# A change to a kernel

A Trainium2 kernel in raw Bass. Each change is traced through the code before it is run; then its result is given, and at the end why.

## The inputs

From the reference program:

~~~python
kernel_name = 'mk_flamingo_gated_d2_seqx_r4_47b527'
~~~

The reference program's inputs, by name, type and shape:

~~~text
x: float32 [16, 128, 512]
ctx_2048: float32 [16, 128, 512]
mask_BxS2_bk0: bool [16, 128]
g_xattn: float32 [2]
g_ffn: float32 [2]
L0_xattn_norm_w: float32 [512]
L0_xattn_wq: float32 [512, 512]
L0_xattn_wk: float32 [512, 512]
L0_xattn_wv: float32 [512, 512]
L0_xattn_wo: float32 [512, 512]
L0_xattn_wg: float32 [512, 512]
L0_ffn_weight: float32 [512, 512]
L0_ffn_bias: float32 [512]
L1_ffn_gate_w: float32 [16, 512]
L1_ffn_expert_bias: float32 [16]
L1_ffn_w1: float32 [16, 512, 352]
L1_ffn_w2: float32 [16, 352, 512]
L1_ffn_w3: float32 [16, 512, 352]
L1_ffn_sw1: float32 [512, 704]
L1_ffn_sw2: float32 [704, 512]
L1_ffn_sw3: float32 [512, 704]
~~~

## The kernel

This version passes the check below. Parts that the changes do not touch are left out, as marked.

~~~python
from contextlib import ExitStack
import concourse.bass as bass
from concourse import mybir
ALU = mybir.AluOpType
ACT = mybir.ActivationFunctionType
AX = mybir.AxisListType
F32 = mybir.dt.float32
F32R = mybir.dt.float32r
BF16 = mybir.dt.bfloat16
U8 = mybir.dt.uint8
U32 = mybir.dt.uint32
I32 = mybir.dt.int32
P = 128
NB, S, D = 16, 128, 512
KC = D // P
GB = 4
NG = NB // GB
GT = GB * S
NH, HD = 16, 32
HQ = P // HD
# ... lines 21 to 24 left out
E, I, TOPK = 16, 352, 4
EG, TOPG = 4, 2
T_ALL = NB * S
NT = T_ALL * TOPK // P + E
PADS = P
NSH = 2
UT = 4
TRIPS = NT // UT
SCALE_STEPS = 11
IC = [P, P, I - 2 * P]
RAW = 2 * KC * I + 3 * D
# ... lines 36 to 41 stand in the diff
    return pe.matmul(out, lhs(1), rhs(0), start=False, stop=last)
def program(nc, x, ctx_in, mask, g_x, g_f, norm_w, wq, wk, wv, wo, wg, fw, fb,
            gate_w, ebias, w1, w2, w3, sw1, sw2, sw3, out):
    with ExitStack() as top:
        def sb(name, shape, dt=F32):
            return top.enter_context(nc.sbuf_tensor(name, shape, dt))
        X = sb("X", [P, NB, D])
        bst = sb("bst", [P, NB, 6])
        mean = sb("mean", [P, NB])
        rstd = sb("rstd", [P, NB])
# ... lines 52 to 55 left out
        onesF = sb("onesF", [P, P])
        onesB = sb("onesB", [P, P], BF16)
# ... lines 58 to 63 stand in the diff
            parts[f"passed_{e}"] = top.enter_context(nc.semaphore(f"passed_{e}"))
        attention_and_ternary(nc, parts, x, g_x, g_f, fw, fb, ctx_in, mask, norm_w, wq, wk, wv, wo, wg, sw1, sw2, sw3)
        experts(nc, parts, gate_w, ebias, w1, w2, w3, sw1, sw2, sw3, out)
def row_scale(dve, c, done, tiles, eps):
    t, bst, mean = c["tmp16"][:, :, tiles], c["bst"][:, tiles, :], c["mean"][:, tiles]
# ... lines 69 to 83 left out
def shift(dve, c, tiles):
    mean = c["mean"][:, tiles]
    return dve.scalar_tensor_tensor(out=mean, in0=mean, scalar=-1.0, in1=c["rstd"][:, tiles], op0=ALU.mult, op1=ALU.mult)
def row_power(pool, c, done, tiles, powered):
    pool.wait_ge(done, 7)
    pool.tensor_tensor(c["rstd"][:, tiles], c["tmp16"][:, 4, tiles], c["nhalf"][:, tiles], ALU.pow).then_inc(powered, 1)
def attention_and_ternary(nc, c, x, g_x, g_f, fw, fb, ctx_in, mask, norm_w, wq, wk, wv, wo, wg, sw1, sw2, sw3):
    X, identF = c["X"], c["identF"]
    with ExitStack() as st:
        def sb(name, shape, dt=F32):
            return st.enter_context(nc.sbuf_tensor(name, shape, dt))
        def sem(name):
# ... lines 96 to 102 stand in the diff
        mrow = sb("mrow", [P, GB, S], BF16)
        mask_g = sb("mask_g", [P, GB, S], U8)
        CT = sb("CT", [P, 2, D])
        xn = sb("xn", [P, 2, D])
        with ExitStack() as shortly:
            sraw = shortly.enter_context(nc.sbuf_tensor("shared_raw", [P, P + RAW], F32))
        xT = sb("xT", [P, 2, 2, KC, 2 * S], F32R)
# ... lines 110 to 115 stand in the diff
        pT = sb("pT", [P, 2, HQ, S])
        mx, neg = sb("mx", [P, 2, HQ]), sb("neg", [P, 2, HQ])
        sums, some, rec = sb("sums", [P, 2, NH]), sb("some", [P, 2, NH]), sb("rec", [P, 2, NH])
        o = sb("o", [P, D])
# ... lines 120 to 125 left out
        uT = sb("fuT", [P, D], BF16)
# ... lines 127 to 136 left out
        aCX = [CT[:, n, :] for n in range(2)] + [qT[:, 0, :, :].rearrange("p k t -> p (k t)")[:, n * D:(n + 1) * D] for n in range(2)]
# ... lines 138 to 140 left out
        T, M, SC = bank("T", 2), bank("M", 2), bank("SC", 2)
# ... lines 142 to 151 left out
        NU, NH2 = NB * HQ, 2 * NB
        TILED = ("xT", "cT", "v", "g", "rc", "bc", "on", "oT", "oP", "st", "sf", "sx", "nm", "mk", "u", "uT", "fm")
        def steps(text, g):
            out = []
            for word in text.split():
                if word == "sw":
                    out.append((word, 0))
                    continue
                kind, *nums = word.split(".")
                nums = [int(n) if n.lstrip("-").isdigit() else n for n in nums]
                if kind in TILED:
                    nums[0] += GB * g
                    if not 0 <= nums[0] < NB:
                        continue
                elif kind in ("q", "k"):
                    nums[0] += 2 * g
                    if nums[0] >= NB // 2:
                        continue
                elif kind in ("Sa", "Sb", "pv"):
                    nums[0] += 2 * GB * g
                    if nums[0] >= NH2:
                        continue
                elif kind in ("sm", "pT"):
                    nums[0] += NQ * g
                    if nums[0] >= NU:
                        continue
                elif kind in ("ra", "rb", "rd"):
                    nums[0] += 2 * g
                    if not 0 <= nums[0] < NB // 2:
                        continue
                    nums[0] += FIRST
                elif kind in ("xa", "xb", "xd"):
                    kind = "r" + kind[1]
                out.append((kind, *nums))
            return out
# ... lines 187 to 191 left out
        plan = steps(start, 0)
# ... lines 193 to 206 left out
        plan += steps(
# ... lines 208 to 211 left out
            "sf.-1 v.2 bc.1 pv.3 on.1 oT.1 pT.8 ta.0 tb.0 g.2 Sa.5 pT.9 Sb.5 sm.10 sm.11 tc.0 an.0 qh.0 ks.0 "
            "oP.1 st.0 pv.4 g.3 pT.10 Sa.6 pT.11 rc.2 Sb.6 sm.12 sm.13 an.1 qh.1 ks.1 "
            "bc.2 pv.5 on.2 oT.2 st.1 pT.12 v.3 Sa.7 pT.13 Sb.7 sm.14 sm.15 ra.0 "
            "oP.2 rb.0 pv.6 pT.14 rc.3 aS.0.0 pT.15 aT.0 rd.0 bc.3 pv.7 on.3 oT.3 u.0 aS.0.1 ag.0.0 aT.1 aS.0.2 ag.0.1 "
# ... lines 216 to 222 stand in the diff
            text = [between.get(m, "")]
            if m + 3 < MS:
# ... lines 225 to 229 left out
            if n == 2 and 1 <= b + 1 < NB and b:
                text += [f"aT.{b + 1}"]
            text += [f"ap.{b}.{n}" if n < KC - 1 else f"aO.{b}"]
            if n == KC - 1 and b + 2 < NB:
                text += [f"qh.{b + 2} ks.{b + 2}"]
# ... lines 235 to 243 stand in the diff
        order = {}
        for kinds in ((k,) for k in {s[0] for s in plan}):
            order[kinds] = {s: i + 1 for i, s in enumerate([s for s in plan if s[0] in kinds])}
        for kinds in (SPLIT, T_KINDS, BY_ACT, BY_DVE, M_KINDS, X_UPD, STATS, PV):
            order[kinds] = {s: i + 1 for i, s in enumerate([s for s in plan if s[0] in kinds])}
        def at(kinds, s):
            return order[kinds].get(s, 0)
        def up_to(kinds, sub, n):
            return len([s for s in list(order[kinds])[:max(n, 0)] if s[0] in sub])
        def wait(eng, sem_, n):
            if n > 0:
                eng.wait_ge(sem_, n)
        w_in = {n: sem(f"w_in_{n}") for n in ORDER}
        g_in, nw_in, mask_in, mg_in, b_in, c_in, f_in = (sem(n) for n in (
            "g_in", "nw_in", "mask_in", "mg_in", "b_in", "c_in", "f_in"))
        x_in = [sem(f"x_in{q}") for q in range(NG)]
        zeroed, consts, gates_bc, tg_ready, hg_ready, b_ready = (sem(n) for n in (
            "zeroed", "consts", "gates_bc", "tg_ready", "hg_ready", "b_ready"))
        m_ready, m_tr, m_col = sem("m_ready"), sem("m_tr"), sem("m_col")
        w_tr, w_hi, w_lo = sem("w_tr"), sem("w_hi"), sem("w_lo")
        seen, scales, powered, x_norm, mrow_ready = (sem(n) for n in ("seen", "scales", "powered", "x_norm", "mrow_ready"))
        t_fill, t_hi, t_lo, m_fill, m_act, m_dve = (sem(n) for n in ("t_fill", "t_hi", "t_lo", "m_fill", "m_act", "m_dve"))
        s_half, s_fill, s_out, p_exp, pv = (sem(n) for n in ("s_half", "s_fill", "s_out", "p_exp", "pv"))
        o_norm, r_out, o_hi, o_lo = (sem(n) for n in ("o_norm", "r_out", "o_hi", "o_lo"))
        added, biased, q_step, f_step, some_ok = (sem(n) for n in ("added", "biased", "q_step", "f_step", "some_ok"))
# ... lines 269 to 274 stand in the diff
            return (j // 2 * 2 + r % 2) * HQ + r // 2 * 2 + j % 2
        def summed(eng, m):
# ... lines 277 to 281 left out
        def projected(eng, n, t):
            eng.wait_ge(m_fill, at(M_KINDS, (n, t, KC - 1) if n in "qk" else (n, t)))
        with nc.Block() as block:
            @block.sync
            def _(sp):
# ... lines 287 to 313 left out
                sp.dma_start(brow[:, :], fb.rearrange("(a n) -> a n", a=1).to_broadcast([P, D])).then_inc(b_in, 16)
                for q, n in ((1, "k"), (2, "q"), (3, "v")):
                    sp.wait_ge(w_tr, KC * (ORDER.index(n) + 1))
                    load_x(q)
                for s in plan:
                    if s[0] == "cx":
                        b = s[1]
                        if b < 2:
                            sp.wait_ge(t_fill, at(T_KINDS, ("cT", NB - 2 + b)))
                        elif b < GB:
                            sp.wait_ge(s_fill, 4 * (NB - 2))
                        else:
# ... lines 326 to 331 stand in the diff
                        projected(sp, "k", NB // 2 - 1)
# ... lines 333 to 337 left out
                    elif s[0] == "cT" and s[1] % 2 and s[1] + 1 < NB:
                        sp.wait_ge(t_fill, at(T_KINDS, s))
# ... lines 340 to 347 left out
            def _(pool):
# ... lines 349 to 361 left out
                def power(i, second):
                    t, nh = c["tmp16"][:, :, scaled[i]], c["nhalf"][:, scaled[i]]
                    src, dst = (6, 5) if second else (4, 3)
# ... lines 365 to 375 left out
                        pool.tensor_tensor(c["rstd"][:, tiles], c["tmp16"][:, 4, tiles], c["nhalf"][:, tiles], ALU.pow)\
# ... lines 377 to 404 left out
            def _(pe):
# ... lines 406 to 419 left out
                def transposes(s, tf):
                    kind, t, bk = s[0], s[1], T[(tf - 1) % 2]
                    if kind == "ft":
                        for k in range(KC):
# ... lines 424 to 430 stand in the diff
                    i.then_inc(t_fill, 1)
# ... lines 432 to 456 left out
                for s in plan:
# ... lines 458 to 460 left out
                    elif kind in T_KINDS:
                        tf = at(T_KINDS, s)
                        wait(pe, t_hi, tf - 2)
# ... lines 464 to 469 stand in the diff
                            pe.wait_ge(c_in, 16 * (t // 2 + 1))
                        elif kind == "pT":
                            pe.wait_ge(p_exp, t + 1)
                        elif kind == "uT":
# ... lines 474 to 478 left out
                    elif kind == "aS":
# ... lines 480 to 482 left out
                        if m < 2:
                            pe.wait_ge(p_exp, NU - 1 + m)
# ... lines 485 to 574 left out
            def _(act):
# ... lines 576 to 579 left out
                for s in plan:
# ... lines 581 to 587 left out
                    elif kind in T_KINDS:
                        tf = at(T_KINDS, s)
                        src = T[(tf - 1) % 2][:, :]
                        act.wait_ge(t_fill, tf)
                        if kind == "aT":
                            if t < 2:
                                projected(act, "v", NB - 1)
# ... lines 595 to 600 stand in the diff
                            dst = (xT if kind == "xT" else cT)[:, t // 2 % 2, 0, :, t % 2 * S:(t % 2 + 1) * S]
                            act.activation(dst, src.rearrange("p (k t) -> p k t", k=KC), ACT.Copy).then_inc(t_hi, 1)
                        elif kind == "pT":
                            wait(act, pv, at(PV, ("pv", t // 2 - 1)))
                            act.activation(pT[:, t % 2, :, :].rearrange("p j m -> p (j m)"), src, ACT.Copy).then_inc(t_hi, 1)
                        elif kind == "uT":
                            wait(act, m_fill, at(M_KINDS, ("fm", t - 1)))
                            if t == 0:
                                act.wait_ge(t_fill, at(T_KINDS, ("ft", KC - 1)))
                            act.activation(uT[:, :], src, ACT.Copy, bias=-ROUND).then_inc(t_hi, 1)
                        else:
                            act.activation(wT[:, :, t * P:(t + 1) * P],
                                           src.bitcast(BF16)[:, 0:D].rearrange("p (k n) -> p k n", k=KC), ACT.Copy)\
                                .then_inc(t_hi, 1)
                    elif kind in BY_ACT:
                        mf = at(M_KINDS, s)
                        src = M[(mf - 1) % 2][:, :]
                        act.wait_ge(m_fill, mf)
                        if kind == "g":
                            wait(act, m_dve, at(BY_DVE, ("oP", t - 2)))
                            act.activation(gs[:, t % 2, :], src, ACT.Tanh, scale=0.5).then_inc(m_act, 1)
                        elif kind == "fg":
                            act.activation(grow[:, t * P:(t + 1) * P], src[:, 0:P], ACT.Copy, scale=c["tg"][:, 2:3])\
                                .then_inc(m_act, 1)
                        else:
# ... lines 626 to 631 stand in the diff
                            act.wait_ge(t_fill, at(T_KINDS, ("xT", NB - 2 + t)))
                        else:
                            act.wait_ge(aq_lo, t - 1)
                        act.activation(axn[:, t % 2, :], X[:, t, :], ACT.Identity, scale=c["rstd"][:, t:t + 1],
                                       bias=c["mean"][:, t:t + 1]).then_inc(a_norm, 1)
                    elif kind == "qh":
# ... lines 638 to 642 left out
                        act.activation(aq[:, t % 2, 0, :], axn[:, t % 2, :], ACT.Copy).then_inc(aq_hi, 1)
# ... lines 644 to 651 left out
                    elif kind == "sm":
# ... lines 653 to 657 left out
                        for slot in range(HQ):
                            at_ = t % HQ * HQ + slot
                            i = act.activation(pr[:, t % 2, slot, :], SC[t % 2][:, slot * S:(slot + 1) * S], ACT.Exp, scale=SCALE0,
                                               bias=neg[:, t % 2, slot:slot + 1], accum_out=sums[:, t // HQ % 2, at_:at_ + 1])
# ... lines 662 to 671 left out
            def _(dve):
# ... lines 673 to 676 left out
                def scale_a(i):
                    tiles = scaled[i]
                    t, bst = c["tmp16"][:, :, tiles], c["bst"][:, tiles, :]
                    mean, diff, squares, var, r1 = c["mean"][:, tiles], t[:, 0, :], t[:, 1, :], t[:, 2, :], t[:, 3, :]
# ... lines 681 to 698 left out
                    scale_step(i, 11, dve.tensor_tensor(c["rstd"][:, scaled[i]], t[:, 3, :], t[:, 5, :], ALU.mult))
                def scale_c(i):
                    tiles, n = fresh[i], A_STEPS * i
                    t, bst, mean = c["tmp16"][:, :, tiles], c["bst"][:, tiles, :], c["mean"][:, tiles]
# ... lines 703 to 720 left out
                    step(1, dve.tensor_scalar(u[:, :], X[:, t, :], c["mean"][:, t:t + 1], c["rstd"][:, t:t + 1],
                                              ALU.subtract, ALU.mult))
# ... lines 723 to 751 left out
                for s in plan:
# ... lines 753 to 770 left out
                    elif kind == "ag":
                        n, m = s[2], KC * t + s[2]
                        dve.wait_ge(as_hi, m + 1)
                        dve.tensor_tensor(as_[:, n, 1, :], asg[:, n, :], as_[:, n, 0, :].bitcast(F32), ALU.subtract).then_inc(as_lo, 1)
                    elif kind == "aO":
# ... lines 776 to 778 left out
                        dve.scalar_tensor_tensor(out=X[:, t, :], in0=M[(mf - 1) % 2][:, :], scalar=c["tg"][:, 1:2], in1=X[:, t, :],
                                                 op0=ALU.mult, op1=ALU.add).then_inc(m_dve, 1)
                        dve.wait_ge(m_dve, at(BY_DVE, s))
                        dve.bn_stats(c["bst"][:, t, :], X[:, t, :]).then_inc(a_seen, 1)
                    elif kind == "aT":
                        tf = at(T_KINDS, s)
# ... lines 785 to 790 stand in the diff
                        a = xT if kind == "xT" else cT
                        hi_, lo_ = (a[:, t // 2 % 2, h, :, t % 2 * S:(t % 2 + 1) * S] for h in range(2))
                        dve.tensor_tensor(lo_, T[(tf - 1) % 2][:, :].rearrange("p (k t) -> p k t", k=KC), hi_.bitcast(F32),
                                          ALU.subtract).then_inc(t_lo, 1)
                    elif kind in STATS:
                        if kind == "sx":
                            dve.wait_ge(x_in[t // GB], 16)
                        else:
                            dve.wait_ge(added, at(X_UPD, ("oP" if kind == "st" else "fm", t)))
                        dve.bn_stats(c["bst"][:, t, :], X[:, t, :]).then_inc(seen, 1)
# ... lines 801 to 810 left out
                        dve.tensor_scalar(xn[:, t % 2, :], X[:, t, :], c["mean"][:, t:t + 1], c["rstd"][:, t:t + 1],
                                          ALU.subtract, ALU.mult).then_inc(x_norm, 1)
# ... lines 813 to 848 left out
                    elif kind == "rc":
                        dve.wait_ge(p_exp, HQ * t + HQ)
                        wait(dve, pv, at(PV, ("bc", t - 2)))
# ... lines 852 to 854 left out
                    elif kind == "on":
                        dve.wait_ge(pv, at(PV, ("pv", 2 * t + 1)))
                        dve.wait_ge(r_out, t + 1)
                        dve.tensor_tensor(o[:, :], O[:, :], o[:, :], ALU.mult).then_inc(o_norm, 1)
                    elif kind == "oT":
                        hi_, lo_ = (oT[:, h, :, :].rearrange("p k t -> p (k t)") for h in range(2))
# ... lines 861 to 867 stand in the diff
        m = dict(meta=sb("m_meta", [1, META], I32),
                 pos=sb("m_pos", [P, NB, 8]), vals=sb("m_vals", [P, NB, TOPK, 3]), rows_d=rows_d, out_rows=out.rearrange("b p d -> (b p) d"),
                 stored=st.enter_context(nc.semaphore("stored")),
                 first=sb("m_first", [P, 2, D]), g_in=[st.enter_context(nc.semaphore(f"g_in{b}")) for b in range(UT)],
# ... lines 872 to 898 left out
def routing_and_shared_expert(nc, c, m, gate_w, ebias, w1, w2, w3, sw1, sw2, sw3):
    X = c["X"]
    with ExitStack() as st:
        def sb(name, shape, dt=F32):
            return st.enter_context(nc.sbuf_tensor(name, shape, dt))
        def sem(name):
            return st.enter_context(nc.semaphore(name))
        def bank(name, n):
            return [st.enter_context(nc.psum_tensor(f"{name}{i}", [P, 512], F32)) for i in range(n)]
        XT = sb("XT", [P, NG, 2, KC, GT], F32R)
        r13, r2 = raw13(m, slice(0, 1)), raw2(m, slice(0, 1))
        r1, r3 = r13[:, :, 0, :], r13[:, :, 1, :]
        W1, W3, W2 = [m["W13"][:, :, :, 0, :]], [m["W13"][:, :, :, 1, :]], [m["W2"][:, :, :, :]]
        sl = m["first"]
        h = sb("eh", [P, 1, D])
        hT = sb("ehT", [P, 2, 3, GT], F32R)
        A, B, Y = bank("eA", 2), bank("eB", 2), bank("eY", 2)
        T = Y
        L, CP = bank("eL", 1)[0], bank("eC", 1)[0]
# ... lines 918 to 920 left out
        gwT = sb("egwT", [P, KC, 2, E], F32R)
# ... lines 922 to 941 left out
        tri, bias = sb("r_tri", [P, EG, EG]), sb("r_bias", [P, E])
# ... lines 943 to 950 left out
        NX = 4
        with ExitStack() as shortly:
            before_w1, before_w3, before_w2 = (shortly.enter_context(nc.sbuf_tensor(f"before_{n}", [P, w], F32))[:, :]
                                               for n, w in (("w1", 2 * KC * I), ("w3", 2 * KC * I), ("w2", 6 * D)))
# ... lines 955 to 961 stand in the diff
            early[:, n * NB * E:(n + 1) * NB * E].rearrange("p (t e) -> p t e", t=NB) for n in range(6))
        early = early[:, 6 * NB * E:]
        top8 = early[:, 0:NB * 8].rearrange("p (t n) -> p t n", t=NB)
        grp = early[:, NB * 8:NB * 20].rearrange("p (n t g) -> p n t g", n=3, t=NB)
# ... lines 966 to 968 left out
        early = before_w2
# ... lines 970 to 974 left out
        (g_in, scales, powered, tri_ok, gt, g_hi, g_lo, bias_ps, normed, t_fill, t_hi, t_lo, logits, sig, routed,
         iotas, counted, sel_ok, meta_ok, pads_in) = (
            sem(f"e_{n}") for n in ("g_in", "scales", "powered", "tri", "gt", "g_hi", "g_lo", "bias_ps", "normed",
                                    "t_fill", "t_hi", "t_lo", "logits", "sig", "routed", "iotas", "counted", "sel_ok",
# ... lines 979 to 985 stand in the diff
        spare_ok, spot_set, spare_ps = (sem(f"e_{n}") for n in ("spare_ok", "spot_set", "spare_ps"))
        tab_a_set, tab_b_set, tab_used = (sem(f"e_{n}") for n in ("tab_a_set", "tab_b_set", "tab_used"))
        NU = NSH * NG
        ab_fill, a_out, b_out, h_hi, h_lo, y_fill, y_out = (sem(f"e{n}") for n in (
# ... lines 990 to 997 stand in the diff
        def part(b, n):
            q1, q3, q2 = (r1, r3, r2) if b else c["shared_raw"]
            raw, dst, pp, ks = ((q1, W1[b], P, slice(0, KC)), (q3, W3[b], P, slice(0, KC)), (q2, W2[b], P, slice(0, 2)),
                                (q2, W2[b], IC[2], slice(2, 3)))[n]
            return raw[0:pp, ks, :], dst[0:pp, 0, ks, :], dst[0:pp, 1, ks, :]
        def wait(eng, s_, n):
            if n > 0:
                eng.wait_ge(s_, n)
        with nc.Block() as block:
            @block.sync
            def _(sp):
                def load_second():
                    b = 1
                    cols = slice(b * I, (b + 1) * I)
                    sp.dma_start(r1[:, :, :], sw1[:, cols].rearrange("(k p) i -> p k i", p=P)).then_inc(w13_in, 16)
                    sp.dma_start(r3[:, :, :], sw3[:, cols].rearrange("(k p) i -> p k i", p=P)).then_inc(w13_in, 16)
                    sp.dma_start(r2[:, 0:2, :], sw2[b * I:b * I + 2 * P, :].rearrange("(k p) i -> p k i", p=P)).then_inc(w2_in, 16)
# ... lines 1015 to 1022 stand in the diff
                load_second()
# ... lines 1024 to 1028 left out
                sp.wait_ge(ab_fill, 3 * (NG + 2))
# ... lines 1030 to 1040 left out
            def _(pool):
# ... lines 1042 to 1084 left out
                for b in range(NX):
                    pool.wait_ge(row_out[b], 16 * NB // NX)
                for b in range(2):
                    pool.wait_ge(b_out, 3 * NU - 1 + b)
                    gather(pool, m, b)
            @block.tensor
            def _(pe):
                def gate():
                    pe.wait_ge(g_in, 32)
                    for k in range(KC):
                        i = pe.transpose(G[:, k * E:(k + 1) * E], gw[:, k * P:(k + 1) * P], c["identF"][0:E, 0:E])
# ... lines 1096 to 1102 stand in the diff
                    else:
                        pe.wait_ge(lg_out, g)
                    for k in range(KC):
                        pe.matmul(L[0:2 * E, :], gwT[:, k, :, :].rearrange("p h e -> p (h e)"), XT[:, g, 0, k, :],
                                  start=k == 0, stop=False)
                        i = pe.matmul(L[0:E, :], gwT[:, k, 0, :], XT[:, g, 1, k, :], start=False, stop=k == KC - 1)
                    i.then_inc(lg_fill, 1)
                def logit_rows(g):
                    pe.wait_ge(lg_out, g + 1)
                    for t in range(g * GB, (g + 1) * GB):
                        i = pe.matmul(LR[:, t * E:(t + 1) * E], lgT[:, t % GB * P:(t % GB + 1) * P], fold, start=True, stop=True)
                    i.then_inc(logits, 1)
                def hidden(q, halves=(0, 1)):
                    u, ch = q // 3, q % 3
                    b, gr = u // NG, u % NG
# ... lines 1118 to 1124 stand in the diff
                        for k in range(KC):
                            x_ = mm3(pe, bk[0:IC[ch], :], lambda j: W_[:, j, k, cols],
                                     lambda j: XT[:, gr, j, k, :], k == 0, k == KC - 1)
                    if 1 in halves:
                        x_.then_inc(ab_fill, 1)
                def outer(u):
                    b = u // NG
                    pe.wait_ge(w_lo, PARTS * (b + 1))
                    if u == NU - 1:
# ... lines 1134 to 1184 left out
                def counts():
                    pe.wait_ge(sel_ok, 1)
                    pe.wait_ge(tri_ok, 4)
# ... lines 1188 to 1205 stand in the diff
                        logit_rows(t // GB - 1)
                logit(NG - 1)
                hidden(3)
# ... lines 1209 to 1225 left out
            def _(act):
                def split_hi(b, n):
                    raw, hi, _ = part(b, n)
                    if b:
                        act.wait_ge(w13_in if n < 2 else w2_in, 32)
                    else:
                        act.wait_ge(c["sw13_in"] if n < 2 else c["sw2_in"], 32)
                    act.activation(hi, raw, ACT.Copy).then_inc(w_hi, 1)
                def logits_out(g):
                    act.wait_ge(lg_fill, g + 1)
                    wait(act, logits, g)
                    act.activation(lgT, L[0:2 * E, :], ACT.Copy).then_inc(lg_out, 1)
                def gated(q):
# ... lines 1239 to 1244 left out
                    act.activation(hT[0:n, 0, q % 3, :], h[0:n, 0, :], ACT.Copy).then_inc(h_hi, 1)
                def norm(t):
# ... lines 1247 to 1270 stand in the diff
                        logits_out(t // GB - 1)
                    if t % GB == GB - 1 and t > GB:
                        gated(t // GB - 1)
                logits_out(NG - 1)
                act.wait_ge(logits, NG)
                act.activation(s, LR.rearrange("p (t e) -> p t e", t=NB), ACT.Sigmoid).then_inc(sig, 1)
                for q in range(3, 3 * NU):
                    gated(q)
                    if q == SPLIT_AT[0]:
                        act.wait_ge(pads_in, 16)
                        for b in range(NX):
                            act.wait_ge(row_out[b], 16 * NB // NX)
# ... lines 1283 to 1294 left out
            def _(dve):
# ... lines 1296 to 1306 left out
                gm, gr, gs = grp[:, 0, :, :], grp[:, 1, :, :], grp[:, 2, :, :]
# ... lines 1308 to 1396 left out
                def table_rows():
                    top = m["pos"][:, :, 0:TOPK]
# ... lines 1399 to 1481 left out
                def split_lo(n, b=1):
                    raw, hi, lo = part(b, n)
                    dve.wait_ge(w_hi, PARTS * b + n + 1)
                    dve.tensor_tensor(lo, raw, hi.bitcast(F32), ALU.subtract).then_inc(w_lo, 1)
                def gated(q):
# ... lines 1487 to 1489 left out
                    dve.tensor_tensor(h[0:n, 0, :], B[q % 2][0:n, :], sl[0:n, q % 2, :], ALU.mult).then_inc(b_out, 1)
# ... lines 1491 to 1514 stand in the diff
                        gated(t // GB - 1)
# ... lines 1516 to 1557 left out
def expert_tiles(nc, c, m, w1, w2, w3):
    identF = c["identF"]
    with ExitStack() as st:
        def sb(name, shape, dt=F32):
            return st.enter_context(nc.sbuf_tensor(name, shape, dt))
        def sem(name):
            return st.enter_context(nc.semaphore(name))
        def bank(name, n):
            return [st.enter_context(nc.psum_tensor(f"{name}{i}", [P, 512], F32)) for i in range(n)]
# ... lines 1567 to 1572 left out
        xT = sb("t_xT", [P, 2, 2, KC, P], F32R)
# ... lines 1574 to 1587 left out
        with nc.Block() as block:
# ... lines 1589 to 1699 left out
            def _(act):
# ... lines 1701 to 1705 left out
                def y_out(b):
                    act.activation(ys[:, (b - 1) % UT, :], Y[(b - 1) % 2][:, :], ACT.Copy,
                                   scale=wcol[:, (b - 1) % UT:(b - 1) % UT + 1]).then_inc(y_evac, 1)
# ... lines 1709 to 1819 left out
~~~

## The check

Each version is built for the chip and then run in the instruction-level simulator with its race detector on. The run must end, and the outputs must be finite and agree with the reference within bounds. A version can fail by a data race, a semaphore race, a deadlock, NaN or inf, wrong values, a read of memory that it has not written, or a refusal by the build. The simulator fills memory that was never written with NaN and refuses most reads of bytes that still belong to an earlier tile.

## Change 1, to the kernel above

~~~diff
--- before.py
+++ after.py
@@ -36,6 +36,7 @@
 AT_FIRST, AT_NEXT, AT_PLACE, AT_USE = 0, NT + 1, 2 * NT + 1, 3 * NT + 2
 AT_ONE, AT_TWO, AT_TRIPS = AT_USE + TRIPS, AT_USE + TRIPS + 1, AT_USE + TRIPS + 2
 META = AT_TRIPS + 1
+EARLY, XT_PAD, ROWS_PAD = 2, 2560, 432
 def mm3(pe, out, lhs, rhs, first, last):
     pe.matmul(out, lhs(0), rhs(0), start=first, stop=False)
     pe.matmul(out, lhs(0), rhs(1), start=False, stop=False)
@@ -58,6 +59,8 @@
         tg = sb("tg", [P, 4])
         parts = dict(X=X, bst=bst, mean=mean, rstd=rstd, tmp16=tmp16, identF=identF, identB=identB, onesF=onesF,
                      onesB=onesB, nhalf=nhalf, tg=tg)
+        parts["rows_d"] = nc.dram_tensor("rows_d", [T_ALL + PADS, D], F32, kind="Internal").ap()
+        parts["row_out"] = [top.enter_context(nc.semaphore(f"row_out{b}")) for b in range(GB)]
         for n in ("sw13_in", "sw2_in"):
             parts[n] = top.enter_context(nc.semaphore(n))
         for e in ("pool", "sp", "dve", "act"):
@@ -96,7 +99,11 @@
             return st.enter_context(nc.semaphore(name))
         def bank(name, n):
             return [st.enter_context(nc.psum_tensor(f"{name}{i}", [P, 512], F32)) for i in range(n)]
-        W = {n: sb(f"W{n}", [P, 2, KC, D], F32R) for n in "kqvgo"}
+        W = {n: sb(f"W{n}", [P, 2, KC, D], F32R) for n in "kqv"}
+        with ExitStack() as shortly:
+            xt0 = shortly.enter_context(nc.sbuf_tensor("columns_first", [P, XT_PAD + 2 * KC * GT], F32R))[:, XT_PAD:]
+        XT0 = xt0.rearrange("p (h k t) -> p h k t", h=2, k=KC)
+        W.update({n: sb(f"W{n}", [P, 2, KC, D], F32R) for n in "go"})
         nw = sb("nw", [P, KC])
         hg = sb("hg", [P, 1])
         mcol = sb("mcol", [P, NB])
@@ -110,6 +117,9 @@
         cT = sb("cT", [P, 2, 2, KC, 2 * S], F32R)
         qT = sb("qT", [P, 2, KC, 2 * S])
         kT = sb("kT", [P, 2, KC, 2 * S])
+        with ExitStack() as shortly:
+            rows = shortly.enter_context(nc.sbuf_tensor("rows_first", [P, ROWS_PAD + GB * D], F32))[:, ROWS_PAD:]
+        rows = c["rows"] = rows.rearrange("p (b d) -> p b d", b=GB)
         va = sb("va", [P, NH, HD])
         gs = sb("gs", [P, 2, D])
         pr = sb("pr", [P, 2, HQ, S])
@@ -216,7 +226,8 @@
             "oP.3 uT.0 u.1 fm.0 ", NG - 1)
         between = {2: "uT.-3", 3: "sf.-4", 4: "fm.-3 st.-2", 6: "st.-1", 8: "ra.-1 sf.-3", 10: "rb.-1", 12: "rd.-1 u.-2", 17: "uT.-2",
                    18: "u.-1", 20: "fm.-2", 23: "uT.-1", 25: "sf.-2", 26: "fm.-1", 28: "sw", 30: "sf.-1", 32: "ta.1", 34: "tb.1", 36: "tc.1",
-                   44: "ta.2", 48: "tb.2", 50: "tc.2", 52: "ta.3", 56: "tb.3", 58: "tc.3"}
+                   44: "ta.2", 48: "tb.2", 50: "tc.2", 52: "ta.3", 54: "rn.0", 56: "tb.3 rn.1", 58: "tc.3", 60: "rT.0",
+                   62: "rT.1"}
         MS = NB * KC
         for m in range(MS):
             b, n = m // KC, m % KC
@@ -235,9 +246,10 @@
             if n == KC - 1 and b + GB < NB:
                 text += [f"cx.{b + GB}"]
             plan += steps(" ".join(text), NG)
+        plan += steps("rn.2 rn.3", NG)
         fresh = [slice(0, 3 * GB), slice(3 * GB, NB), slice(0, 2 * GB), slice(2 * GB, 3 * GB)]
         scaled = [slice(0, GB), slice(GB, 2 * GB), slice(2 * GB, NB)] + [slice(2 * p, 2 * p + 2) for p in range(NB // 2)]
-        SPLIT, T_KINDS = ("xT", "cT", "aT"), ("xT", "cT", "aT", "pT", "uT", "ft")
+        SPLIT, T_KINDS = ("xT", "cT", "aT", "rT"), ("xT", "cT", "aT", "rT", "pT", "uT", "ft")
         BY_ACT, BY_DVE = ("q", "k", "g", "fg"), ("v", "oP", "fm", "aO")
         M_KINDS, X_UPD, STATS = BY_ACT + BY_DVE, ("oP", "fm"), ("sx", "st", "sf")
         PV = ("pv", "bc")
@@ -269,6 +281,7 @@
         ac_in = [sem(f"ac_in{n}") for n in range(GB)]
         a_norm, aq_hi, ak_hi, aq_lo, as_fill, as_hi, as_lo, as_used, a_scales, a_powered, a_seen, a_shift = (sem(n) for n in (
             "a_norm", "aq_hi", "ak_hi", "aq_lo", "as_fill", "as_hi", "as_lo", "as_used", "a_scales", "a_powered", "a_seen", "a_shift"))
+        row_ready = sem("row_ready")
         U_STEPS, F_STEPS, A_STEPS = 6, 8, 7
         RING = SC + [O, REC]
         def col_of(j, r):
@@ -326,6 +339,9 @@
                             sp.wait_ge(t_fill, at(T_KINDS, ("aT", b - GB)))
                             sp.wait_ge(aq_lo, b - GB + 1)
                         sp.dma_start(aCX[b % GB], ctx_in[b]).then_inc(ac_in[b % GB], 16)
+                    elif s[0] == "rn":
+                        sp.wait_ge(row_ready, s[1] + 1)
+                        sp.dma_start(c["rows_d"][s[1] * P:(s[1] + 1) * P, :], rows[:, s[1], :]).then_inc(c["row_out"][s[1]], 16)
                     elif s[0] == "sw":
                         projected(sp, "g", NB - 1)
                         projected(sp, "v", NB - 1)
@@ -424,7 +440,7 @@
                             i = pe.transpose(bk[:, :].bitcast(BF16)[:, k * P:(k + 1) * P], uT[:, k * P:(k + 1) * P],
                                              c["identB"][:, :])
                     else:
-                        src = {"aT": lambda k: aCX[t % GB][:, k * P:(k + 1) * P], "xT": lambda k: xn[:, t % 2, k * P:(k + 1) * P], "cT": lambda k: CT[:, t % 2, k * P:(k + 1) * P],
+                        src = {"rT": lambda k: rows[:, t, k * P:(k + 1) * P], "aT": lambda k: aCX[t % GB][:, k * P:(k + 1) * P], "xT": lambda k: xn[:, t % 2, k * P:(k + 1) * P], "cT": lambda k: CT[:, t % 2, k * P:(k + 1) * P],
                                "pT": lambda k: pr[:, t % 2, k, :], "uT": lambda k: u[:, k * P:(k + 1) * P]}[kind]
                         for k in range(KC):
                             i = pe.transpose(bk[:, k * P:(k + 1) * P], src(k), identF[:, :])
@@ -464,6 +480,8 @@
                         wait(pe, t_lo, up_to(T_KINDS, SPLIT, tf - 2))
                         if kind == "xT":
                             pe.wait_ge(x_norm, t + 1)
+                        elif kind == "rT":
+                            pe.wait_ge(row_ready, t + 1)
                         elif kind == "aT":
                             pe.wait_ge(ac_in[t % GB], 16 * (t // GB + 1))
                         elif kind == "cT":
@@ -595,6 +613,11 @@
                             else:
                                 summed(act, KC * (t - 2) + KC - 1)
                             act.activation(avT[:, t % 2, 0, :], src, ACT.Copy).then_inc(t_hi, 1)
+                        elif kind == "rT":
+                            projected(act, "g", NB - 1)
+                            projected(act, "oP", NB - 1)
+                            act.activation(XT0[:, 0, :, t * P:(t + 1) * P], src.rearrange("p (k n) -> p k n", k=KC), ACT.Copy)\
+                                .then_inc(t_hi, 1)
                         elif kind in SPLIT:
                             wait(act, m_fill, max(at(M_KINDS, (n, b)) for n in "gv" for b in (t // 2 * 2 - 4, t // 2 * 2 - 3)))
                             wait(act, m_fill, max(at(M_KINDS, (n, t // 2 - 2, KC - 1)) for n in "qk"))
@@ -626,6 +649,13 @@
                             wait(act, s_out, 8 * (2 * t - 2))
                             act.activation((qT if kind == "q" else kT)[:, t % 2, s[2], :], src[:, 0:2 * S], ACT.Copy)\
                                 .then_inc(m_act, 1)
+                    elif kind == "rn":
+                        act.wait_ge(a_shift, 3)
+                        act.wait_ge(m_dve, at(BY_DVE, ("oP", NB - 1)))
+                        act.wait_ge(t_fill, at(T_KINDS, ("pT", NU - 1)))
+                        act.wait_ge(pv, at(PV, ("pv", NH2 - 1)))
+                        act.activation(rows[:, t, :], X[:, t, :], ACT.Identity, scale=c["rstd"][:, t:t + 1],
+                                       bias=c["mean"][:, t:t + 1]).then_inc(row_ready, 1)
                     elif kind == "an":
                         act.wait_ge(a_shift, 1 if t < fresh[0].stop else 2)
                         if t < 2:
@@ -785,6 +815,11 @@
                         dve.wait_ge(t_hi, tf)
                         dve.tensor_tensor(avT[:, t % 2, 1, :], T[(tf - 1) % 2][:, :], avT[:, t % 2, 0, :].bitcast(F32), ALU.subtract)\
                             .then_inc(t_lo, 1)
+                    elif kind == "rT":
+                        tf = at(T_KINDS, s)
+                        dve.wait_ge(t_hi, tf)
+                        dve.tensor_tensor(XT0[:, 1, :, t * P:(t + 1) * P], T[(tf - 1) % 2][:, :].rearrange("p (k n) -> p k n", k=KC),
+                                          XT0[:, 0, :, t * P:(t + 1) * P].bitcast(F32), ALU.subtract).then_inc(t_lo, 1)
                     elif kind in SPLIT:
                         tf = at(T_KINDS, s)
                         dve.wait_ge(t_hi, tf)
@@ -861,7 +896,7 @@
                         dve.wait_ge(o_hi, t + 1)
                         dve.tensor_tensor(lo_, o[:, :], hi_.bitcast(F32), ALU.subtract).then_inc(o_lo, 1)
 def experts(nc, c, gate_w, ebias, w1, w2, w3, sw1, sw2, sw3, out):
-    rows_d = nc.dram_tensor("rows_d", [T_ALL + PADS, D], F32, kind="Internal").ap()
+    rows_d = c["rows_d"]
     with ExitStack() as st:
         def sb(name, shape, dt=F32):
             return st.enter_context(nc.sbuf_tensor(name, shape, dt))
@@ -955,7 +990,7 @@
         for W_, n, k, w in ((W1, "W1", KC, I), (W3, "W3", KC, I), (W2, "W2", 3, D)):
             W_.append(sb(f"e{n}1", [P, 2, k, w], F32R))
         early = before_w1
-        xn = early[:, 0:NX * D].rearrange("p (b d) -> p b d", b=NX)
+        xn = c["rows"]
         zrow = early[:, NX * D:(NX + 1) * D]
         early = before_w3
         above, same, before0, before1, s, sel = (
@@ -979,7 +1014,7 @@
                                     "meta_ok", "pads_in"))
         shifted = sem("e_shifted")
         meta_ps = sem("e_meta_ps")
-        row_out = [sem(f"e_row_out{b}") for b in range(NX)]
+        row_out = c["row_out"]
         w13_in, w2_in, w_hi, w_lo = sem("ew13_in"), sem("ew2_in"), sem("ew_hi"), sem("ew_lo")
         lg_fill, lg_out, table_ok = sem("e_lg_fill"), sem("e_lg_out"), sem("e_table_ok")
         x13_in, x2_in, x13_hi = sem("ex13_in"), sem("ex2_in"), sem("ex13_hi")
@@ -990,8 +1025,7 @@
             "ab_fill", "a_out", "b_out", "h_hi", "h_lo", "y_fill", "y_out"))
         stored = m["stored"]
         PARTS = 4
-        FIRST_SPLIT_AT, FIRST_LOW_AT = (1, 4, 5), (0, 1, 5, 6)
-        ROWS_DVE = 3
+        FIRST_LOW_AT = (3, 5, 6, 7)
         SPLIT_AT = (8, 9, 13, 14)
         EXPERT_AT = (20, 21, 22, 23)
         TABLE_AT = {12 + n: (2 * n, 2 * n + 1) for n in range(NB // 2)}
@@ -1015,8 +1049,8 @@
                     sp.dma_start(r2[0:IC[2], 2, :], sw2[b * I + 2 * P:(b + 1) * I, :]).then_inc(w2_in, 16)
                 sp.dma_start(gw, gate_w).then_inc(g_in, 16)
                 sp.dma_start(b1[:, :], ebias.rearrange("(a n) -> a n", a=1)).then_inc(g_in, 16)
-                for t in range(NB):
-                    sp.wait_ge(normed, t + 1)
+                for t in range(NX, NB):
+                    sp.wait_ge(normed, t - NX + 1)
                     sp.dma_start(m["rows_d"][t * P:(t + 1) * P, :], xn[:, t % NX, :]).then_inc(row_out[t % NX], 16)
                 sp.wait_ge(iotas, 1)
                 sp.dma_start(m["rows_d"][T_ALL:T_ALL + PADS, :], zrow).then_inc(pads_in, 16)
@@ -1096,7 +1130,7 @@
                     i.then_inc(gt, 1)
                     pe.matmul(L[:, 0:E], c["onesF"][0:1, :], b1[:, :], start=True, stop=True).then_inc(bias_ps, 1)
                 def logit(g):
-                    pe.wait_ge(t_lo, GB * (g + 1))
+                    pe.wait_ge(t_lo, GB * (g + 1) - EARLY)
                     if g == 0:
                         pe.wait_ge(g_lo, 2)
                         pe.wait_ge(routed, 1)
@@ -1118,7 +1152,7 @@
                     if gr == 0 and ch == 0:
                         pe.wait_ge(w_lo, PARTS * b + 2)
                     if b == 0 and ch == 0:
-                        pe.wait_ge(t_lo, GB * (gr + 1))
+                        pe.wait_ge(t_lo, GB * (gr + 1) - EARLY)
                     wait(pe, b_out, q - 1)
                     cols = slice(ch * P, ch * P + IC[ch])
                     for W_, bk in [((W1[b], A[q % 2]), (W3[b], B[q % 2]))[n] for n in halves]:
@@ -1188,18 +1222,20 @@
                     chosen = selB[:, :, :].rearrange("p t e -> p (t e)")
                     pe.matmul(PT, triB[:, :], chosen, start=True, stop=True)
                     pe.matmul(CT_, c["onesB"][:, :], chosen, start=True, stop=True).then_inc(counted, 1)
-                for t in range(NB):
-                    pe.wait_ge(normed, t + 1)
-                    if t >= 2:
-                        pe.wait_ge(t_lo, t - 1)
+                for t in range(EARLY, NB):
+                    wait(pe, normed, t - NX + 1)
+                    wait(pe, t_lo, t - 1 - EARLY)
                     for k in range(KC):
                         i = pe.transpose(T[t % 2][:, k * P:(k + 1) * P], xn[:, t % NX, k * P:(k + 1) * P], c["identF"][:, :])
                     i.then_inc(t_fill, 1)
-                    if t == 1:
+                    if t == 3:
                         gate()
-                    if t % GB == 1 and t > GB:
+                    if t == GB + 1:
+                        logit(0)
+                        hidden(0, (0,))
+                    if t % GB == 1 and t > 2 * GB:
                         logit(t // GB - 1)
-                    if t % GB == 2 and t > GB:
+                    if t % GB == 2 and t > 2 * GB:
                         hidden(t // GB - 1, (0,))
                     if t % GB == 3 and t > GB:
                         hidden(t // GB - 1, (1,))
@@ -1247,24 +1283,27 @@
                     if t == 3 * GB:
                         act.wait_ge(shifted, 1)
                     if t >= NX:
-                        act.wait_ge(t_fill, t - NX + 1)
+                        wait(act, t_fill, t - NX + 1 - EARLY)
                         act.wait_ge(row_out[t % NX], 16 * (t // NX))
                     act.activation(xn[:, t % NX, :], X[:, t, :], ACT.Identity, scale=c["rstd"][:, t:t + 1],
                                    bias=c["mean"][:, t:t + 1]).then_inc(normed, 1)
-                split_hi(0, 0)
-                for t in range(NB):
-                    if t == 2:
+                norm(NX)
+                for t in range(EARLY, NB):
+                    act.wait_ge(t_fill, t + 1 - EARLY)
+                    act.activation(XT[:, t // GB, 0, :, t % GB * P:(t % GB + 1) * P], T[t % 2][:, :].rearrange("p (k n) -> p k n", k=KC),
+                                   ACT.Copy).then_inc(t_hi, 1)
+                    if t == 5:
+                        split_hi(0, 1)
+                    for n in {2: (), 3: (5,), 4: (6,), 5: (7,), 6: (8, 9)}.get(t, (t + 3,)):
+                        if n < NB:
+                            norm(n)
+                    if t == 3:
                         act.wait_ge(gt, 1)
                         act.activation(gwT[:, :, 0, :], G.rearrange("p (k e) -> p k e", k=KC), ACT.Copy).then_inc(g_hi, 1)
-                    act.wait_ge(t_fill, t + 1)
-                    act.activation(XT[:, t // GB, 0, :, t % GB * P:(t % GB + 1) * P], T[t % 2][:, :].rearrange("p (k n) -> p k n", k=KC),
-                                   ACT.Copy).then_inc(t_hi, 1)
-                    if t == 0:
-                        act.wait_ge(normed, ROWS_DVE)
-                    if t + 3 < NB:
-                        norm(t + 3)
-                    if t in FIRST_SPLIT_AT:
-                        split_hi(0, 1 + FIRST_SPLIT_AT.index(t))
+                        split_hi(0, 0)
+                    if t == 6:
+                        split_hi(0, 2)
+                        split_hi(0, 3)
                     if t == 2 * GB - 1:
                         act.wait_ge(w_lo, PARTS)
                     if t % GB == 1 and t > GB:
@@ -1491,24 +1530,21 @@
                     dve.wait_ge(h_hi, q + 1)
                     dve.tensor_tensor(hT[0:n, 1, q % 3, :], h[0:n, 0, :], hT[0:n, 0, q % 3, :].bitcast(F32),
                                       ALU.subtract).then_inc(h_lo, 1)
-                for t in range(ROWS_DVE):
-                    dve.tensor_scalar(xn[:, t, :], X[:, t, :], c["rstd"][:, t:t + 1], c["mean"][:, t:t + 1], ALU.mult, ALU.add)\
-                        .then_inc(normed, 1)
                 dve.tensor_tensor(fold, c["identF"][0:2 * E, 0:E], c["identF"][0:2 * E, E:2 * E], ALU.add).then_inc(g_lo, 1)
                 row_scale(dve, c, scales, slice(3 * GB, NB), 1e-5)
-                for t in range(NB):
-                    if t == 2:
+                for t in range(EARLY, NB):
+                    if t == GB:
+                        dve.wait_ge(powered, 1)
+                        shift(dve, c, slice(3 * GB, NB)).then_inc(shifted, 1)
+                    dve.wait_ge(t_hi, t + 1 - EARLY)
+                    dve.tensor_tensor(XT[:, t // GB, 1, :, t % GB * P:(t % GB + 1) * P], T[t % 2][:, :].rearrange("p (k n) -> p k n", k=KC),
+                                      XT[:, t // GB, 0, :, t % GB * P:(t % GB + 1) * P].bitcast(F32), ALU.subtract).then_inc(t_lo, 1)
+                    if t == 3:
                         dve.wait_ge(g_hi, 1)
                         dve.tensor_tensor(gwT[:, :, 1, :], G.rearrange("p (k e) -> p k e", k=KC),
                                           gwT[:, :, 0, :].bitcast(F32), ALU.subtract).then_inc(g_lo, 1)
                         dve.wait_ge(bias_ps, 1)
                         dve.tensor_copy(bias[:, :], L[:, 0:E]).then_inc(routed, 1)
-                    if t == GB:
-                        dve.wait_ge(powered, 1)
-                        shift(dve, c, slice(3 * GB, NB)).then_inc(shifted, 1)
-                    dve.wait_ge(t_hi, t + 1)
-                    dve.tensor_tensor(XT[:, t // GB, 1, :, t % GB * P:(t % GB + 1) * P], T[t % 2][:, :].rearrange("p (k n) -> p k n", k=KC),
-                                      XT[:, t // GB, 0, :, t % GB * P:(t % GB + 1) * P].bitcast(F32), ALU.subtract).then_inc(t_lo, 1)
                     if t in FIRST_LOW_AT:
                         split_lo(FIRST_LOW_AT.index(t), 0)
                     if t % GB == GB - 1 and t > GB:
~~~

### Trace

1. Hunks in order.
- Constants `EARLY, XT_PAD, ROWS_PAD = 2, 2560, 432`.
- `rows_d` and the four `row_out` semaphores move to `program`.
- `columns_first` [P, 2560+4096] F32R is allocated and freed between Wv and Wg; `XT0` is its tail.
- `rows_first` [P, 432+2048] F32 is allocated and freed after `kT`; `rows` is its tail, stored as `c["rows"]`.
- The plan gains `rn.0..3`, `rT.0`, `rT.1`; `rT` joins `SPLIT` and `T_KINDS`; new semaphore `row_ready`.
- SP: `rn` stores `rows[:, t]` to `rows_d`, incrementing `row_out[t]`.
- PE: `rT` transposes `rows[:, t]` after `row_ready`.
- ACT: `rT` writes `XT0[:, 0]`, `rn` writes `rows`. DVE: `rT` writes `XT0[:, 1]`.
- Expert phase: `xn = c["rows"]`, `row_out` shared; loops start at `EARLY` or `NX`; waits on `t_lo`, `t_fill`, `t_hi`, `normed` shift; the DVE `xn` block goes; `gate`, `hidden(0, (0,))`, `split_hi`, `split_lo` move.

2. Plan indices. `steps(..., NG)` is called with g = 4. `rn` and `rT` are not in `TILED` and match no other branch, so `rn.0` stays `("rn", 0)`. Rows 0..3 and columns 0, 1 are meant, and produced. `t_fill`, `t_hi` and `t_lo` counts come from `order`, which includes `rT` in both tuples; ACT increments `t_hi` and DVE `t_lo` once per `rT`, so the counts agree.

3. What `columns_first` overlays. Each W holds 2·4·512 = 4096 fp32 per partition. `columns_first` starts where Wg starts. Its tail spans elements 2560..6656 from there: the last 1536 of Wg and the first 2560 of Wo. Can ACT overwrite weights still being read? `projected(act, "g", NB - 1)` and `projected(act, "oP", NB - 1)` wait on `m_fill` for the last matmuls of those kinds. The DVE write follows through `dve.wait_ge(t_hi, tf)`. Any later reader of Wg or Wo would be in lines left out.

4. What `rows_first` overlays. After it come `va` (16·32 = 512), `gs` (1024), `pr` (1024), `pT` (1024). The tail spans 432..2480: the end of `va`, all of `gs`, 944 elements of `pr`. The `rn` waits are `pv` for the last `pv` (reads `va`), `m_dve` for the last `oP` (the reader of `gs`, as the `g` step's wait shows), `t_fill` for the last `pT` (reads `pr`). All three tenants are covered.

5. Inputs of `rn`. It reads `X[:, t]`, `rstd`, `mean` for t = 0..3 after `act.wait_ge(a_shift, 3)`. `fresh[2]` is `slice(0, 2 * GB)`, so the third shift (`tc.2`, m = 50) covers tiles 0..7, and `rn.0` comes at m = 54. `rows` is written by ACT, then read by SP and PE after `row_ready` ≥ t+1, all under the name `rows_first`. That closes the attention side.

6. Legality. `rows` is F32 SBUF, transposed with `identF` into a PSUM bank. `XT0[:, 0, :, t*P:(t+1)*P]` is [128, 4, 128], matching `src.rearrange(..., k=KC)`. The DVE op has one PSUM input and one SBUF input. Offsets 2560·4 and 432·4 are multiples of 4 bytes. The growth in space is transient: both tensors are freed at once.

7. Expert-phase counts, PE. The loop runs t = 2..15, so transpose t leaves `t_fill` = t−1, and `t_hi`, `t_lo` likewise. `wait(pe, t_lo, t - 1 - EARLY)`: t = 4 waits 1 (tile 2 left T[0]); t = 15 waits 12 (tile 13). `normed` now counts from `norm(4)` = 1; ACT issues norms 4, 5, 6, 7, 8, 9, then 10..15 for t = 7..12. PE t = 4 waits 1, t = 15 waits 12. SP waits `t - NX + 1`, the same values. `logit(g)` waits 4(g+1)−2: 2 for g = 0 (tile 3), 14 for g = 3 (tile 15). Every value is reached.

8. Slot reuse in `xn`. `norm(4)` waits `t_fill` ≥ −1 (skipped) and `row_out[0]` ≥ 16, from the attention-phase store. `norm(6)` waits `t_fill` ≥ 1, the transpose of tile 2 from slot 2. `norm(9)` waits 4, tile 5 from slot 1, and `row_out[1]` ≥ 32. Each `row_out[b]` ends at 16 + 3·16 = 64 = `16 * NB // NX`, matching the pool and ACT waits. One DMA is in flight per semaphore, since each norm waits for the previous store of its slot.

9. Removed block. The DVE `xn` writes carried `normed` increments only; `act.wait_ge(normed, ROWS_DVE)` went with them, and ACT is now the sole incrementer of `normed`.

10. Deadlock around t = 5. PE at t = 5 runs `logit(0)`: `t_lo` ≥ 2, `g_lo` ≥ 2, `routed` ≥ 1. DVE has given these by the end of t = 3: `t_lo` before its wait for `g_hi`, the second `g_lo` and `routed` after `g_hi`, which ACT gives at t = 3 after `gt` from `gate()` at PE t = 3. `hidden(0, (0,))` waits `w_lo` ≥ 2: `split_lo(0)` at DVE t = 3 needs `split_hi(0, 0)` (ACT t = 3); `split_lo(1)` at DVE t = 5 needs `split_hi(0, 1)` at ACT t = 5, which needs `t_fill` ≥ 4, given before PE blocks. ACT t = 4 `norm(6)` needs only `t_fill` ≥ 1. `logits_out(0)` at ACT t = 5 waits `lg_fill` ≥ 1, from `logit(0)`. `split_lo(2)`, `(3)` at t = 6, 7 follow `split_hi` at t = 6, and `w_lo` ≥ 4 is met at ACT t = 7. No cycle shows.

11. Who writes `XT` tiles 0 and 1? `XT = sb("XT", [P, NG, 2, KC, GT], F32R)` is a new tensor of the expert phase. Its writers are ACT's `XT[:, t // GB, 0, :, t % GB * P:...]` and DVE's `XT[:, t // GB, 1, ...]`, both now in `for t in range(EARLY, NB)`. For group 0 they write columns 256..511 only (t = 2, 3). Columns 0..255 of `XT[:, 0, h, k, :]` are written by no printed instruction under the name `XT`. The `rT` steps write them under `columns_first`; the change relies on `XT_PAD` placing `XT0` at the address of `XT[:, 0]`.

12. The read. `logit(0)` at PE t = 5 issues `pe.matmul(L[0:2 * E, :], gwT..., XT[:, g, 0, k, :], ...)` with g = 0, k = 0, over all 512 columns; `hidden(0, (0,))` reads the same range. Whether the addresses coincide depends on the allocations in lines 872 to 898, which are left out. Either case fails: if they coincide, the bytes were last written as `columns_first`, an earlier tile, and the simulator refuses such a read; if not, they are unwritten or another tile's.

13. `xn` in the expert phase. It is read through the `rows_first` handle, whose slots 2, 3 were written under that same name by `rn.2`, `rn.3`. Whether an expert-phase tensor overlays those bytes depends on allocations left out. Lines 1083 onward read no further new name.

14. Weighing. Counts, waits and overlays in steps 2 to 10 close. The read of `XT[:, 0, 0, 0, 0:256]` in `logit(0)` occurs on every schedule and touches bytes never written as `XT`. A race on overlaid bytes in the attention phase is possible only through unseen readers, so it ranks lower. The forecast is a refused read of memory that still belongs to an earlier tile.

Verdict before the run: it reads memory that it has not written, or goes out of bounds (chance of passing: 14 in 100).

### Result

The version read memory that it had not written, or went out of bounds.

~~~text
RuntimeError: Attempt to read data for sbuf tensor XT (id: 68) accessed memory that's potentially conflicting with
  - columns_first (line 104, 
~~~

## Why change 1 failed

Another version passed the same check. Against the failing version:

~~~diff
--- before.py
+++ after.py
@@ -102,7 +102,7 @@
         W = {n: sb(f"W{n}", [P, 2, KC, D], F32R) for n in "kqv"}
         with ExitStack() as shortly:
             xt0 = shortly.enter_context(nc.sbuf_tensor("columns_first", [P, XT_PAD + 2 * KC * GT], F32R))[:, XT_PAD:]
-        XT0 = xt0.rearrange("p (h k t) -> p h k t", h=2, k=KC)
+        XT0 = c["XT0"] = xt0.rearrange("p (h k t) -> p h k t", h=2, k=KC)
         W.update({n: sb(f"W{n}", [P, 2, KC, D], F32R) for n in "go"})
         nw = sb("nw", [P, KC])
         hg = sb("hg", [P, 1])
@@ -941,6 +941,7 @@
         def bank(name, n):
             return [st.enter_context(nc.psum_tensor(f"{name}{i}", [P, 512], F32)) for i in range(n)]
         XT = sb("XT", [P, NG, 2, KC, GT], F32R)
+        columns = [c["XT0"]] + [XT[:, g, :, :, :] for g in range(1, NG)]
         r13, r2 = raw13(m, slice(0, 1)), raw2(m, slice(0, 1))
         r1, r3 = r13[:, :, 0, :], r13[:, :, 1, :]
         W1, W3, W2 = [m["W13"][:, :, :, 0, :]], [m["W13"][:, :, :, 1, :]], [m["W2"][:, :, :, :]]
@@ -1137,9 +1138,9 @@
                     else:
                         pe.wait_ge(lg_out, g)
                     for k in range(KC):
-                        pe.matmul(L[0:2 * E, :], gwT[:, k, :, :].rearrange("p h e -> p (h e)"), XT[:, g, 0, k, :],
+                        pe.matmul(L[0:2 * E, :], gwT[:, k, :, :].rearrange("p h e -> p (h e)"), columns[g][:, 0, k, :],
                                   start=k == 0, stop=False)
-                        i = pe.matmul(L[0:E, :], gwT[:, k, 0, :], XT[:, g, 1, k, :], start=False, stop=k == KC - 1)
+                        i = pe.matmul(L[0:E, :], gwT[:, k, 0, :], columns[g][:, 1, k, :], start=False, stop=k == KC - 1)
                     i.then_inc(lg_fill, 1)
                 def logit_rows(g):
                     pe.wait_ge(lg_out, g + 1)
@@ -1158,7 +1159,7 @@
                     for W_, bk in [((W1[b], A[q % 2]), (W3[b], B[q % 2]))[n] for n in halves]:
                         for k in range(KC):
                             x_ = mm3(pe, bk[0:IC[ch], :], lambda j: W_[:, j, k, cols],
-                                     lambda j: XT[:, gr, j, k, :], k == 0, k == KC - 1)
+                                     lambda j: columns[gr][:, j, k, :], k == 0, k == KC - 1)
                     if 1 in halves:
                         x_.then_inc(ab_fill, 1)
                 def outer(u):
@@ -1290,7 +1291,7 @@
                 norm(NX)
                 for t in range(EARLY, NB):
                     act.wait_ge(t_fill, t + 1 - EARLY)
-                    act.activation(XT[:, t // GB, 0, :, t % GB * P:(t % GB + 1) * P], T[t % 2][:, :].rearrange("p (k n) -> p k n", k=KC),
+                    act.activation(columns[t // GB][:, 0, :, t % GB * P:(t % GB + 1) * P], T[t % 2][:, :].rearrange("p (k n) -> p k n", k=KC),
                                    ACT.Copy).then_inc(t_hi, 1)
                     if t == 5:
                         split_hi(0, 1)
@@ -1537,8 +1538,8 @@
                         dve.wait_ge(powered, 1)
                         shift(dve, c, slice(3 * GB, NB)).then_inc(shifted, 1)
                     dve.wait_ge(t_hi, t + 1 - EARLY)
-                    dve.tensor_tensor(XT[:, t // GB, 1, :, t % GB * P:(t % GB + 1) * P], T[t % 2][:, :].rearrange("p (k n) -> p k n", k=KC),
-                                      XT[:, t // GB, 0, :, t % GB * P:(t % GB + 1) * P].bitcast(F32), ALU.subtract).then_inc(t_lo, 1)
+                    dve.tensor_tensor(columns[t // GB][:, 1, :, t % GB * P:(t % GB + 1) * P], T[t % 2][:, :].rearrange("p (k n) -> p k n", k=KC),
+                                      columns[t // GB][:, 0, :, t % GB * P:(t % GB + 1) * P].bitcast(F32), ALU.subtract).then_inc(t_lo, 1)
                     if t == 3:
                         dve.wait_ge(g_hi, 1)
                         dve.tensor_tensor(gwT[:, :, 1, :], G.rearrange("p (k e) -> p k e", k=KC),
~~~

The change moved the transposes of tiles 0 and 1 into the attention phase, where the `rT` steps write them through `XT0`, a view of `columns_first`. The expert phase then allocates `XT = sb("XT", [P, NG, 2, KC, GT], F32R)` and fills it only `for t in range(EARLY, NB)`. Group 0 gets columns 256..511 (t = 2, 3) under `XT`, and columns 0..255 never. PE's first read of group 0 is `XT[:, g, 0, k, :]` in `logit(0)` at t = 5, over all 512 columns. The message names the two tensors but not the instruction, so that matmul is the likely reader.

The deciding rule is the check's: most reads of bytes that still belong to an earlier tile are refused under a new name. In the passing kernel `for t in range(NB)` wrote all four tiles of group 0 as `XT`.

The repair exports `c["XT0"]` and builds `columns = [c["XT0"]] + [...]`, so every write and read of group 0 uses the `columns_first` handle. That cures the refused read: in the printed lines nothing reads group 0 under the name `XT` any more, and `XT0` need not sit exactly on `XT[:, 0]`. The data still depends on `XT_PAD` to keep `XT0` clear of bytes that the expert phase writes through other tensors, such as groups 1 to 3 of `XT`.

On a chip the failing version reads the right bytes only if `XT0` sits exactly on `XT[:, 0]`. The message shows overlap, not exact alignment, and the allocations are left out; not run.

The trace in hindsight. Steps 11 and 12 decided it: columns 0..255 of group 0 have no writer named `XT`, and `logit(0)` reads all 512. Step 10's "only" is too strong: `norm(6)` also waits for `row_out[2]` ≥ 16, which the store of `rn.2` gives, so its conclusion stands.

The message narrows step 12's split: `XT` does overlap `columns_first`, though it does not show that the addresses coincide exactly. The passing version keeps `xn = c["rows"]` and the overlay of `columns_first` on Wg and Wo, so step 13's doubt about `rows_first` and step 3's doubt about unseen readers of Wg and Wo raised no failure in the simulator.

Steps 3, 12 and 13 rested on left-out lines and said so. Step 4 inferred the reader of `gs` from a wait. Step 5 took `tc.2` as the third `a_shift` increment without the incrementing line being printed. The trace named no second fault.

To carry over. When a change moves the production of data into an earlier phase through a freed, padded tensor meant to overlay a later allocation, check that every later read of those bytes uses the handle that wrote them, not the new tensor's name.
